# A change to a kernel

A Trainium2 kernel in Tile for eight cores. Each change is traced through the code before it is run; then its result is given, and at the end why.

## The inputs

From the reference program:

~~~python
kernel_name = 'mk_macaron_d1_jaxref_r4_38c966'
~~~

The reference program's inputs, by name, type and shape, before any split over the cores:

~~~text
L0_attn_x: bfloat16 [4, 512, 512]
L0_attn_w_in: bfloat16 [2560, 512]
L0_attn_w_out: bfloat16 [512, 512]
L0_ffn_switch_w: bfloat16 [8, 262144]
L0_ffn_switch_b: bfloat16 [8]
L0_ffn_w1: bfloat16 [8, 32, 32]
L0_ffn_b1: bfloat16 [8, 32]
L0_ffn_w2: bfloat16 [8, 32, 32]
L0_ffn_b2: bfloat16 [8, 32]
L0_ffn_w3: bfloat16 [512, 512]
L0_ffn_b3: bfloat16 [512]
~~~

## The kernel

This version passes the check below.

~~~python
import ml_dtypes
import numpy as np
import concourse.bass as bass
from concourse import mybir
from concourse.libnrt import (
    TRN2_NUM_CORES_PER_NODE as NODE,
    PhysicalAddress,
    get_dma_mask_from_physical,
    logical_to_physical_core_id,
)
BF = mybir.dt.bfloat16
F32 = mybir.dt.float32
U32 = mybir.dt.uint32
I32 = mybir.dt.int32
OP = mybir.AluOpType
AF = mybir.ActivationFunctionType
AX = mybir.AxisListType
GROUPS = [list(range(8))]
LN_EPS = 1e-5
RMS_EPS = 1.1920928955078125e-07
def input_shard_spec():
    return {}
def _constants():
    p = np.arange(128)
    ident = np.eye(128)
    same = (p[:, None] % 32 == p[None, :] % 32)
    spread = np.stack([same & (p[:, None] // 32 == c) for c in range(4)], 1).astype(np.float32)
    diag = (p[:, None] % 32 == np.arange(32)[None, :]).astype(np.float32)
    heads = np.zeros((128, 4, 32))
    for j in range(4):
        heads[p, j, 4 * j + p // 32] = 1.0
    cb = np.concatenate(
        [ident, 2 * ident, diag, heads.reshape(128, 128), spread.reshape(128, 512)], 1
    ).astype(ml_dtypes.bfloat16)
    headsT = np.tile(heads.transpose(2, 1, 0).reshape(32, 512), (4, 1)).astype(ml_dtypes.bfloat16)
    batch = (p[:, None] // 32 == np.arange(4)[None, :]).astype(np.float32)
    odd = np.broadcast_to(np.array([[0.0, 1.0]]), (128, 2))
    cf = np.concatenate([ident, batch, odd], 1).astype(np.float32)
    return cb, headsT, cf
def kernel(tc, ins, outs):
    ET = mybir.EngineType
    with tc.manual_schedule(engines={ET.PE, ET.DVE, ET.Activation, ET.SP, ET.Pool}):
        _body(tc, ins, outs)
def _body(tc, ins, outs):
    ET = mybir.EngineType
    nc = tc.nc
    x = ins["L0_attn_x"]
    w_in, w_out = ins["L0_attn_w_in"], ins["L0_attn_w_out"]
    sw, sb = ins["L0_ffn_switch_w"], ins["L0_ffn_switch_b"]
    w1, b1 = ins["L0_ffn_w1"], ins["L0_ffn_b1"]
    w2, b2 = ins["L0_ffn_w2"], ins["L0_ffn_b2"]
    w3, b3 = ins["L0_ffn_w3"], ins["L0_ffn_b3"]
    out = outs[0]
    cb_np, headsT_np, cf_np = _constants()
    cb_d = nc.inline_tensor(cb_np, name="c_bf")
    headsT_d = nc.inline_tensor(headsT_np, name="c_headsT")
    cf_d = nc.inline_tensor(cf_np, name="c_f32")
    with tc.sbuf_pool(name="c", bufs=1) as cp, tc.sbuf_pool(name="w", bufs=2) as wp, tc.psum_pool(
        name="ps", bufs=4
    ) as pp, tc.psum_pool(name="acc", bufs=3) as ap_, tc.psum_pool(name="dm", bufs=1) as dp:
        def ps(dt=F32, shape=(128, 512)):
            return pp.tile(list(shape), dt, name="ps", tag="ps")
        def acc():
            return ap_.tile([128, 512], F32, name="acc", tag="acc")
        zb = cp.tile([128, 512], BF, name="zb")
        nc.vector.memset(zb[:], 0.0)
        dum = dp.tile([128, 512], F32, name="dum")
        def keep_warm(n):
            for _ in range(n):
                nc.tensor.matmul(dum[:], zb[:, 0:128], zb[:], start=True, stop=True)
        mhalf = cp.tile([128, 8], F32, name="mhalf")
        nc.gpsimd.memset(mhalf[:], -0.5)
        econst = cp.tile([128, 8], F32, name="econst")
        nc.gpsimd.memset(econst[:], float(np.e))
        warm = cp.tile([128, 1], F32, name="warm")
        nc.gpsimd.tensor_tensor(warm[:], econst[:, 0:1], mhalf[:, 0:1], OP.pow)
        sw3 = sw[:, :].rearrange("e (s d) -> s e d", d=512)
        xs = [cp.tile([128, 2, 256], BF, name="xs%d" % g) for g in range(2)]
        ws = cp.tile([128, 8, 256], BF, name="ws")
        cf = cp.tile([128, 134], F32, name="cf")
        xr = cp.tile([128, 2, 512], BF, name="xr")
        W = cp.tile([128, 2, 8, 512], BF, name="W")
        def after(i, what):
            tc.add_manual_dep(
                i.ins, what.ins.name, mybir.DependencyInfo(mybir.DependencyClass.Sync, mybir.DependencyReason.DATA),
                reason="loads start behind an exchange")
        x_rows = x[:, :, :].rearrange("b s d -> (b s) d")
        for arm in tc.SwitchCoreId([ET.SP, ET.Activation], n=NODE):
            r = arm.logical % 8
            for g, eng in enumerate((nc.sync, nc.scalar)):
                eng.dma_start(
                    out=xs[g][:],
                    in_=x[2 * g : 2 * g + 2, r * 64 : r * 64 + 64, :].rearrange("b s (h d) -> (s h) b d", h=2))
            nc.sync.dma_start(out=cf[:], in_=cf_d[:, :])
            for h, eng in enumerate((nc.sync, nc.scalar)):
                eng.dma_start(
                    out=ws[:, 4 * h : 4 * h + 4],
                    in_=sw3[r * 64 : r * 64 + 64, 4 * h : 4 * h + 4, :].rearrange("s e (h d) -> (s h) e d", h=2))
            nc.sync.dma_start(out=xr[:], in_=x_rows[r * 256 : r * 256 + 256, :].rearrange("(t p) d -> p t d", p=128))
        nc.scalar.preload_act_table(AF.Sqrt)
        half_sp = nc.sync.partition_id() % 2
        pid = nc.vector.partition_id()
        slot = (pid // 2) * 2
        half = pid % 2
        wn = cp.tile([128, 2, 2, 32], BF, name="wn")
        nc.gpsimd.dma_start(out=wn[:, 0], in_=w1[:, :, :].rearrange("(c e) f d -> (e f) c d", c=2))
        nc.gpsimd.dma_start(out=wn[:, 1], in_=w2[:, :, :].rearrange("(c e) f d -> (e f) c d", c=2))
        rows = cp.tile([1, 2568], BF, name="rows")
        for w, b in enumerate((b1, b2)):
            nc.gpsimd.dma_start(
                out=rows[:, w * 1024 : w * 1024 + 1024].rearrange("o (e h f) -> o e h f", e=8, h=4),
                in_=b[None, :, None, :].broadcast_to([1, 8, 4, 32]))
        C = cp.tile([128, 928], BF, name="C")
        nc.gpsimd.dma_start(out=C[:], in_=cb_d[:, :])
        nc.gpsimd.dma_start(out=rows[:, 2048:2560], in_=b3[None, :])
        nc.gpsimd.dma_start(out=rows[:, 2560:2568], in_=sb[None, :])
        headsT = cp.tile([128, 4, 128], BF, name="headsT")
        nc.gpsimd.dma_start(out=headsT[:].rearrange("p a b -> p (a b)"), in_=headsT_d[:, :])
        b3row, sbrow = rows[:, 2048:2560], rows[:, 2560:2568]
        idents = cp.tile([128, 2, 128], F32, name="idents")
        for i, f in enumerate((0.5, 2.0)):
            nc.gpsimd.tensor_scalar(idents[:, i], cf[:, 0:128], f, None, OP.mult)
        identh, identd = idents[:, 0], idents[:, 1]
        identb = cp.tile([128, 128], BF, name="identb")
        nc.gpsimd.tensor_scalar(identb[:], cf[:, 0:128], 0.5, None, OP.mult)
        headsQ = cp.tile([128, 4, 4, 128], BF, name="headsQ")
        ident, ident2, DG = C[:, 0:128], C[:, 128:256], C[:, 256:288]
        HEADS = C[:, 288:416].rearrange("p (j h) -> p j h", j=4)
        SPREAD = C[:, 416:928].rearrange("p (e m) -> p e m", e=4)
        W1all = cp.tile([128, 8, 4, 32], BF, name="W1all")
        nc.vector.memset(W1all[:], 0.0)
        W2all = cp.tile([128, 8, 32], BF, name="W2all")
        ball = cp.tile([128, 2, 8], F32, name="ball")
        epst = cp.tile([128, 1], F32, name="epst")
        nc.vector.memset(epst[:], LN_EPS)
        ones1 = cp.tile([1, 128], BF, name="ones1")
        nc.vector.memset(ones1[:], 1.0)
        ones2 = cp.tile([128, 128], BF, name="ones2")
        nc.gpsimd.memset(ones2[:], 1.0)
        onesf = cp.tile([128, 128], F32, name="onesf")
        nc.vector.memset(onesf[:], 1.0)
        every = [cp.tile([128, 8, 512], BF, name="every%d" % t) for t in range(2)]
        def diag_logits(pst, nm):
            msk = wp.tile([128, 8, 32], F32, name="msk" + nm)
            nc.vector.tensor_tensor(
                msk[:], pst.rearrange("p (e m) -> p e m", e=8), DG[:, None, :].broadcast_to([128, 8, 32]), OP.mult)
            part = wp.tile([128, 8], F32, name="part" + nm)
            nc.vector.reduce_sum(part[:], msk[:], AX.X)
            return part
        class Exchange:
            def __init__(self, dst):
                self.dst = dst
                self.cm = tc.collective(replica_groups=GROUPS, shared_outs=[dst], sems=1)
                self.cc = self.cm.__enter__()
            def send(self, src):
                (recv,) = self.cc.sems
                inc = self.cc.remote_dma_broadcast_einops(self.dst, src, remote_sem=recv, repeat="R p f -> S p R f")
                self.cc.wait_inc(recv, inc, acquire=[self.dst])
                self.cm.__exit__(None, None, None)
        def transpose_token_tile(src, dst, t, ev):
            pt = ps(BF, (128, 4, 128))
            for j in range(4):
                nc.tensor.transpose(pt[:, j, :], src[:, j * 128 : (j + 1) * 128], ident)
            ev(dst[:, t], pt[:])
        def layernorms(srcs, dst, keep, st, nm, fill, then):
            mv = wp.tile([128, 2, 2], F32, name="mv" + nm)
            rs = wp.tile([128, 2], F32, name="rs" + nm)
            for t in range(2):
                w = 512 // len(srcs[t])
                for i, src in enumerate(srcs[t]):
                    nc.vector.bn_stats(st[:, t, 6 * i : 6 * i + 6], src[:, 0:w])
                    nc.scalar.copy(keep[:, t, w * i : w * i + w], src[:, 0:w])
                nc.vector.bn_aggr(mv[:, t, :], st[:, t, :])
                nc.gpsimd.tensor_tensor(rs[:, t : t + 1], mv[:, t, 1:2], mhalf[:, 0:1], OP.pow)
            fill()
            for t in range(2):
                nc.vector.tensor_scalar(dst[:, t], keep[:, t], mv[:, t, 0:1], rs[:, t : t + 1], OP.subtract, OP.mult)
                then(t)
        RW = cp.tile([128, 2, 64], BF, name="RW")
        exs = [cp.tile([128, 8], F32, name="ex%d" % i) for i in range(2)]
        never = "max_index over 8 values"
        def ffn(L, xT, fin_acc, nm, ex, early, cut, w3s=None):
            top = wp.tile([128, 8], F32, name="top" + nm)
            idx = wp.tile([128, 8], U32, name="idx" + nm)
            nc.vector.max(top[:], L[:])
            nc.vector.max_index(idx[:], top[:], L[:])
            dl = wp.tile([128, 7], F32, name="dl" + nm)
            nc.vector.tensor_scalar(dl[:], top[:, 1:8], top[:, 0:1], None, OP.subtract)
            nc.gpsimd.tensor_tensor(ex[:, 1:8], econst[:, 1:8], dl[:], OP.pow)
            early()
            def expert(k, engines):
                return nc.values_load(
                    idx[0:1, k : k + 1], engines=engines, min_val=0, max_val=7, skip_runtime_bounds_check_because=never)
            H = wp.tile([128, 2, 2, 512], BF, name="H" + nm)
            z = wp.tile([128, 2, 512], BF, name="z" + nm)
            W2 = wp.tile([128, 2, 32], BF, name="W2" + nm)
            ei, ev = [], [expert(k, [ET.DVE]) for k in range(2)]
            for t in range(2):
                for k in range(2):
                    hp = ps()
                    if t == 0:
                        ei.append(expert(k, [ET.PE, ET.Activation]))
                    nc.tensor.matmul(
                        hp[:], W1all[:, bass.ds(ei[k], 1)].rearrange("p o h f -> p (o h f)"),
                        xT[:, t].rearrange("p j m -> p (j m)"), start=True, stop=True)
                    nc.scalar.activation(H[:, t, k], hp[:], AF.Gelu, bias=ball[:, 0, bass.ds(ei[k], 1)])
            w2 = [W2all[:, bass.ds(e, 1), :].rearrange("p o d -> p (o d)") for e in ev]
            nc.vector.tensor_copy(W2[:, 0], w2[0])
            nc.vector.tensor_scalar(W2[:, 1], w2[1], ex[:, 1:2], None, OP.mult)
            sm = wp.tile([128, 1], F32, name="sm" + nm)
            nc.vector.reduce_sum(sm[:], ex[:], AX.X)
            b2s = wp.tile([128, 1], F32, name="b2s" + nm)
            nc.vector.scalar_tensor_tensor(
                b2s[:], ball[:, 1, bass.ds(ev[1], 1)], ex[:, 1:2], ball[:, 1, bass.ds(ev[0], 1)], OP.mult, OP.add)
            rsm = wp.tile([128, 1], F32, name="rsm" + nm)
            nc.vector.reciprocal(rsm[:], sm[:])
            b2g = wp.tile([128, 1], F32, name="b2g" + nm)
            nc.vector.tensor_tensor(b2g[:], b2s[:], rsm[:], OP.mult)
            xb = wp.tile([128, 2, 512], BF, name="xb" + nm)
            b2b = wp.tile([128, 128], BF, name="b2b" + nm)
            if w3s is not None:
                nc.vector.tensor_scalar(b2b[:], ones2[:], b2g[:], None, OP.mult)
            o = [None, None]
            def experts_out(t, k):
                if k == 0:
                    o[t] = ps()
                for h in range(4):
                    g = slice(32 * h, 32 * h + 32)
                    nc.tensor.matmul(
                        o[t][g, :], W2[g, k], H[g, t, k], start=(k == 0), stop=(k == 1), tile_position=(32 * h, 32 * h))
            def residual(t):
                add = xT[:, t].rearrange("p j m -> p (j m)")
                if w3s is None:
                    nc.vector.tensor_scalar(xb[:, t], add, b2g[:], None, OP.add)
                    add = xb[:, t]
                for q in range(2):
                    m = slice(256 * q, 256 * q + 256)
                    nc.vector.scalar_tensor_tensor(z[:, t, m], o[t][:, m], rsm[:], add[:, m], OP.mult, OP.add)
            def bias2(t, lo, hi):
                nc.tensor.matmul(fin_acc[t, lo][:, 0 : hi - lo], b2b[:], w3s[:, lo:hi], start=False, stop=False)
            def project(t, lo, hi):
                for j in range(4):
                    nc.tensor.matmul(
                        fin_acc[t, lo][:, 0 : hi - lo], z[:, t, j * 128 : (j + 1) * 128], w3T[:, j, lo:hi],
                        start=False, stop=(j == 3))
            if w3s is None:
                for t in range(2):
                    for k in range(2):
                        experts_out(t, k)
                    residual(t)
                for c in cut:
                    project(*c)
            else:
                for k in range(2):
                    experts_out(0, k)
                residual(0)
                experts_out(1, 0)
                for c in cut[:2]:
                    bias2(*c)
                for c in cut[:2]:
                    project(*c)
                experts_out(1, 1)
                residual(1)
                for c in cut[2:]:
                    bias2(*c)
                for c in cut[2:]:
                    project(*c)
        ev1 = cp.tile([128, 8, 8], F32, name="ev1")
        ex1 = Exchange(ev1[:])
        keep_warm(14)
        st2 = cp.tile([128, 4, 2, 6], F32, name="st2")
        mvs = cp.tile([128, 4, 2], F32, name="mvs")
        sds = cp.tile([128, 4], F32, name="sds")
        rss = cp.tile([128, 4], F32, name="rss")
        nbs = cp.tile([128, 1], F32, name="nbs")
        xsn = cp.tile([128, 4, 256], BF, name="xsn")
        P = [slice(0, 2), slice(2, 4)]
        def half_stats(b):
            nc.vector.bn_stats(st2[:, b, 0, :], xs[b // 2][:, b % 2, :])
        def other_half(g):
            nc.vector.stream_shuffle(st2[:, P[g], 1, :], st2[:, P[g], 0, :], [p ^ 1 for p in range(32)])
        def deviations(g):
            for b in range(4)[P[g]]:
                nc.vector.bn_aggr(mvs[:, b, :], st2[:, b].rearrange("p h s -> p (h s)"))
            nc.scalar.activation(sds[:, P[g]], mvs[:, P[g], 1], AF.Sqrt, bias=epst[:])
        def inverse(g):
            nc.vector.reciprocal(rss[:, P[g]], sds[:, P[g]])
        def normalise_batch(b):
            nc.vector.tensor_scalar(xsn[:, b, :], xs[b // 2][:, b % 2, :], mvs[:, b, 0:1], rss[:, b : b + 1], OP.subtract, OP.mult)
        for b in range(3):
            half_stats(b)
        other_half(0)
        half_stats(3)
        deviations(0)
        other_half(1)
        deviations(1)
        inverse(0)
        BSEL = cp.tile([128, 128], F32, name="BSEL")
        nc.vector.tensor_scalar(BSEL[:], onesf[:], cf[:, bass.ds(128 + pid // 2, 1)], None, OP.mult)
        nbs_i = nc.vector.scalar_tensor_tensor(nbs[:], mvs[:, 1, 0:1], -1.0, rss[:, 1:2], OP.mult, OP.mult)
        after(nc.sync.dma_start(out=W[:, 0, 0:4], in_=sw3[bass.ds(half_sp * 256, 128), 0:4, :]), nbs_i)
        nc.scalar.activation(xsn[:, 1, :], xs[0][:, 1, :], AF.Identity, bias=nbs[:], scale=rss[:, 1:2])
        normalise_batch(0)
        inverse(1)
        nc.vector.transpose(out=RW[:, 0, 0:32], in_=wn[:, 0, 0, :])
        for b in (2, 3):
            normalise_batch(b)
        nc.vector.transpose(out=RW[:, 0, 32:64], in_=wn[:, 1, 0, :])
        nc.vector.transpose(out=RW[:, 1, 0:32], in_=wn[:, 0, 1, :])
        nc.vector.transpose(out=RW[:, 1, 32:64], in_=wn[:, 1, 1, :])
        lps = ps()
        for dc in range(8):
            for b in range(4):
                nc.tensor.matmul(
                    lps[32 * b : 32 * b + 32, 0:256], xsn[:, b, dc * 32 : dc * 32 + 32], ws[:, :, dc * 32 : dc * 32 + 32],
                    start=(dc == 0), stop=(dc == 7), tile_position=(0, 32 * b))
        wps = ps(F32, (128, 8, 64))
        for e in range(8):
            nc.tensor.matmul(wps[:, e], SPREAD[:, e % 4], RW[:, e // 4, :], start=True, stop=True)
        for h in range(4):
            nc.scalar.copy(W1all[32 * h : 32 * h + 32, :, h, :], wps[32 * h : 32 * h + 32, :, 0:32])
        nc.scalar.copy(W2all[:], wps[:, :, 32:64])
        bps = ps()
        for e in range(16):
            nc.tensor.matmul(bps[:, e : e + 1], rows[:, e * 128 : e * 128 + 128], ones1[:, 0:1], start=True, stop=True)
        cut1 = [(0, 0, 512), (1, 0, 256), (1, 256, 512)]
        a1 = {}
        for t, lo, hi in cut1:
            a1[t, lo] = acc()
            nc.tensor.matmul(a1[t, lo][:, 0 : hi - lo], ident2, xr[:, t, lo:hi], start=True, stop=False)
            nc.tensor.matmul(a1[t, lo][:, 0 : hi - lo], ones1[:], b3row[:, lo:hi], start=False, stop=False)
        sto = cp.tile([128, 2, 6], F32, name="sto")
        mvo = cp.tile([128, 2, 2], F32, name="mvo")
        nc.vector.bn_stats(sto[:, 0, :], xr[:, 0, :])
        part1 = diag_logits(lps[:, 0:256], "1")
        ex1.send(part1[:])
        sbpad = cp.tile([1, 8, 8], BF, name="sbpad")
        nc.gpsimd.memset(sbpad[:], 0.0)
        for r in range(0, 8, 2):
            nc.gpsimd.tensor_copy(sbpad[:, r, :], sbrow)
        dz = cp.tile([128, 4, 256], F32, name="dz")
        nc.gpsimd.memset(dz[:], 0.0)
        Tt = cp.tile([128, 4, 4], F32, name="Tt")
        nc.gpsimd.memset(Tt[:], 1e-6)
        tt = cp.tile([128, 4, 3], F32, name="tt")
        two = cp.tile([128, 1], F32, name="two")
        nc.gpsimd.memset(two[:], 2.0)
        for e in exs:
            nc.gpsimd.memset(e[:, 0:1], 1.0)
        lst = [cp.tile([128, 2, 18], F32, name="lst%d" % i) for i in range(2)]
        for i, e in enumerate((4 * LN_EPS, LN_EPS)):
            nc.gpsimd.memset(lst[i][:], 0.0)
            nc.gpsimd.memset(lst[i][:, :, 14:15], 512 * e)
        nc.vector.bn_stats(sto[:, 1, :], xr[:, 1, :])
        for t in range(2):
            nc.vector.bn_aggr(mvo[:, t, :], sto[:, t, :])
        nc.vector.tensor_copy(ball[:], bps[:, 0:16].rearrange("p (w e) -> p w e", w=2))
        sdo = cp.tile([128, 2], F32, name="sdo")
        nc.scalar.activation(sdo[:], mvo[:, :, 1], AF.Sqrt, bias=epst[:])
        rso = cp.tile([128, 2], F32, name="rso")
        nc.vector.reciprocal(rso[:], sdo[:])
        xn = cp.tile([128, 2, 512], BF, name="xn")
        xT = cp.tile([128, 2, 4, 128], BF, name="xTa")
        nc.scalar.preload_act_table_set("gelu_and_others")
        def normalise(t):
            nc.vector.tensor_scalar(xn[:, t], xr[:, t], mvo[:, t, 0:1], rso[:, t : t + 1], OP.subtract, OP.mult)
        normalise(0)
        normalise(1)
        l1 = ps()
        nc.tensor.matmul(l1[:, 64:72], ones1[:], sbrow, start=True, stop=True)
        nc.tensor.matmul(l1[:, 0:64], BSEL[:], ev1[:].rearrange("p r e -> p (r e)"), start=True, stop=True)
        xT_ev = []
        for t in range(2):
            transpose_token_tile(xn[:, t], xT, t, lambda o, i: xT_ev.append((o, i)))
        nc.scalar.copy(*xT_ev[0])
        keep_warm(2)
        L1 = wp.tile([128, 8], F32, name="L1")
        e1_done = nc.vector.reduce_sum(L1[:], l1[:, 0:72].rearrange("p (r e) -> p e r", e=8), AX.X)
        w3T = cp.tile([128, 4, 512], BF, name="w3T")
        after(nc.sync.dma_start_transpose(out=w3T[:], in_=w3[:, :]), e1_done)
        winT = cp.tile([128, 5, 4, 512], BF, name="winT")
        for n in (3, 1, 2, 0, 4):
            after(nc.sync.dma_start_transpose(out=winT[:, n], in_=w_in[n * 512 : (n + 1) * 512, :]), e1_done)
        woT = cp.tile([128, 4, 512], BF, name="woT")
        after(nc.sync.dma_start_transpose(out=woT[:], in_=w_out[:, :]), e1_done)
        for e in range(4, 16, 2):
            nc.sync.dma_start(
                out=W[:, e // 8, e % 8 : e % 8 + 2], in_=sw3[bass.ds(half_sp * 256 + e // 8 * 128, 128), e % 8 : e % 8 + 2, :])
        x1T_ev = []
        ffn(L1, xT, a1, "1", exs[0], lambda: nc.vector.tensor_copy(*xT_ev[1]), cut1)
        nc.scalar.preload_act_table_set("sigmoid_and_others")
        xn2 = cp.tile([128, 2, 512], BF, name="xn2")
        x2T = cp.tile([128, 2, 4, 128], BF, name="x2T")
        x1 = cp.tile([128, 2, 512], F32, name="x1")
        a2 = {}
        def inject2(lo, hi):
            nc.tensor.matmul(a2[0, 0][:, lo:hi], identh, x1[:, 0, lo:hi], start=(lo == 0), stop=False)
        def inject2_first():
            keep_warm(2)
            a2[0, 0] = acc()
            inject2(0, 256)
            inject2(256, 384)
        def normalised2(t):
            transpose_token_tile(xn2[:, t], x2T, t, nc.vector.tensor_copy if t else nc.scalar.copy)
            if t == 0:
                inject2(384, 512)
        layernorms(
            [[a1[0, 0]], [a1[1, 0], a1[1, 256]]], xn2, x1, lst[0], "b", inject2_first, normalised2)
        xh = cp.tile([128, 2, 512], BF, name="xh")
        nc.gpsimd.tensor_copy(xh[:, 0], x1[:, 1])
        nc.gpsimd.tensor_tensor(xh[:, 1], x1[:, 1], xh[:, 0], OP.subtract)
        w3p = cp.tile([128, 2, 512], F32, name="w3p")
        w3s = cp.tile([128, 512], BF, name="w3s")
        for i in range(2):
            nc.gpsimd.tensor_tensor(w3p[:, i], w3T[:, 2 * i], w3T[:, 2 * i + 1], OP.add)
        nc.gpsimd.tensor_tensor(w3s[:], w3p[:, 0], w3p[:, 1], OP.add)
        def pair(n, h):
            b = ps(F32, (128, 2, 256))
            for jj in range(2):
                j = 2 * h + jj
                for d in range(4):
                    nc.tensor.matmul(
                        b[:, jj], winT[:, n, d, j * 128 : (j + 1) * 128], x2T[:, :, d, :], start=(d == 0), stop=(d == 3))
            return b
        def big(dt, nm):
            return cp.tile([128, 4, 256], dt, name=nm)
        aa = big(F32, "aa")
        kk, vv, kv = big(BF, "kk"), big(BF, "vv"), big(BF, "kv")
        qq, sq, gt, ng = big(BF, "qq"), big(BF, "sq"), big(BF, "gt"), big(BF, "ng")
        Pc, Pf, uu, hh = big(BF, "Pc"), big(BF, "Pf"), big(BF, "uu"), big(BF, "hh")
        gq, vg, yy = big(BF, "gq"), big(BF, "vg"), big(BF, "yy")
        S = [slice(0, 2), slice(2, 4)]
        fl = "p j m -> p (j m)"
        ch = "p j (c s) -> p (j c) s"
        evc = cp.tile([128, 8, 4], F32, name="evc")
        ms = cp.tile([128, 64], F32, name="ms")
        yb = cp.tile([128, 64], F32, name="yb")
        ybu = cp.tile([128, 64], I32, name="ybu")
        t2 = cp.tile([128, 64], F32, name="t2")
        rib = cp.tile([128, 64], BF, name="rib")
        ssp = ps()
        def rsqrt_pieces():
            yield nc.vector.tensor_scalar(ms[:], ssp[:, 0:64], 1.0 / 32, RMS_EPS, OP.mult, OP.add)
            yield nc.vector.tensor_scalar(ybu[:], ms[:].bitcast(I32), 1, None, OP.logical_shift_right)
            yield nc.vector.tensor_scalar(yb[:].bitcast(I32), ybu[:], -1.0, float(0x5F3759DF), OP.mult, OP.add)
            for it in range(2):
                yield nc.vector.tensor_tensor(t2[:], yb[:], yb[:], OP.mult)
                yield nc.vector.scalar_tensor_tensor(t2[:], t2[:], -0.5, ms[:], OP.mult, OP.mult)
                dst = yb[:] if it < 1 else rib[:]
                yield nc.vector.scalar_tensor_tensor(dst, t2[:], 1.5, yb[:], OP.add, OP.mult)
        rsq = rsqrt_pieces()
        def p_a(h):
            pa = pair(3, h)
            nc.scalar.activation(aa[:, S[h]], pa[:], AF.Sigmoid, bias=two[:])
        def p_a_first():
            pa = [ps(F32, (128, 256)) for _ in range(2)]
            for t in range(2):
                for j in range(2):
                    for d in range(4):
                        nc.tensor.matmul(
                            pa[j][:, t * 128 : t * 128 + 128], winT[:, 3, d, j * 128 : (j + 1) * 128], x2T[:, t, d, :],
                            start=(d == 0), stop=(d == 3))
            for j in range(2):
                nc.scalar.activation(aa[:, j], pa[j][:], AF.Sigmoid, bias=two[:])
        def prefix(sl):
            nc.vector.tensor_scalar(aa[:, sl], aa[:, sl], 0.6, 0.9995, OP.max, OP.min)
            nc.vector.tensor_scalar(
                dz[:, sl].rearrange(ch, c=4)[:, :, 0], aa[:, sl].rearrange(ch, c=4)[:, :, 0], 1e6, None, OP.mult)
            nc.vector.tensor_tensor_scan(
                Pc[:, sl].rearrange(fl), aa[:, sl].rearrange(fl), dz[:, sl].rearrange(fl), 0.0, OP.mult, OP.max)
        def full_prefix(h):
            tot = Pc[:, S[h]].rearrange("p j (c s) -> p j c s", c=4)[:, :, 0:3, 63]
            nc.gpsimd.tensor_scalar(tt[:, S[h]], tot, 1e-6, None, OP.mult)
            for c in range(3):
                nc.gpsimd.tensor_tensor(Tt[:, S[h], c + 1], Tt[:, S[h], c], tt[:, S[h], c], OP.mult)
            nc.gpsimd.tensor_tensor(
                Pf[:, S[h]].rearrange("p j (c s) -> p j c s", c=4), Pc[:, S[h]].rearrange("p j (c s) -> p j c s", c=4),
                Tt[:, S[h], :, None].broadcast_to([128, 2, 4, 64]), OP.mult)
        def head_sums():
            for t in range(4):
                for j in range(4):
                    nc.tensor.matmul(
                        ssp[t * 32 : t * 32 + 32, 0:64], HEADS[:, j, :], sq[:, j, t * 64 : (t + 1) * 64],
                        start=(j == 0), stop=(j == 3), tile_position=(0, t * 32))
        def p_kv(h):
            pk = pair(1, h)
            nc.scalar.activation(kk[:, S[h]], pk[:], AF.Tanh)
            pv = pair(2, h)
            nc.scalar.copy(vv[:, S[h]], pv[:])
        def p_q(h):
            pq = pair(0, h)
            nc.scalar.activation(sq[:, S[h]], pq[:], AF.Square)
            nc.scalar.copy(qq[:, S[h]], pq[:])
        def kv_product(h):
            nc.vector.tensor_tensor(kv[:, S[h]], kk[:, S[h]], vv[:, S[h]], OP.mult)
        def update(j):
            nc.vector.scalar_tensor_tensor(uu[:, j], Pc[:, j], 1.0, kv[:, j], OP.min, OP.mult)
        def scan(j):
            nc.vector.tensor_tensor_scan(hh[:, j], aa[:, j], uu[:, j], 0.0, OP.mult, OP.add)
        for g in range(4):
            nc.vector.tensor_scalar(headsQ[:, g], headsT[:], cf[:, 128 + g : 129 + g], None, OP.mult)
        p_a_first()
        p_a(1)
        for j in range(2):
            prefix(slice(j, j + 1))
        p_kv(0)
        prefix(S[1])
        kv_product(0)
        p_q(0)
        full_prefix(0)
        full_prefix(1)
        nc.gpsimd.tensor_copy(evc[:, 0, 0:1], winT[:, 4, 0, 0:1])
        nc.gpsimd.tensor_copy(evc[:, 0, 0:1], woT[:, 0, 0:1])
        ex2 = Exchange(evc[:])
        for j in range(2):
            update(j)
            scan(j)
        p_q(1)
        pk = pair(1, 1)
        nc.scalar.activation(kk[:, S[1]], pk[:], AF.Tanh)
        head_sums()
        for j in range(2, 4):
            pv = ps(F32, (128, 256))
            for d in range(4):
                nc.tensor.matmul(
                    pv[:], winT[:, 2, d, j * 128 : (j + 1) * 128], x2T[:, :, d, :], start=(d == 0), stop=(d == 3))
            nc.scalar.copy(vv[:, j], pv[:])
        def weight(j):
            nc.vector.scalar_tensor_tensor(kv[:, j], Pc[:, j], 1.0, kk[:, j], OP.min, OP.mult)
        next(rsq)
        next(rsq)
        weight(2)
        next(rsq)
        weight(3)
        next(rsq)
        nc.vector.tensor_tensor(uu[:, 2], kv[:, 2], vv[:, 2], OP.mult)
        next(rsq)
        nc.vector.tensor_tensor(uu[:, 3], kv[:, 3], vv[:, 3], OP.mult)
        next(rsq)
        scan(2)
        scan(3)
        nc.gpsimd.tensor_tensor(t2[:], yb[:], yb[:], OP.mult)
        nc.gpsimd.tensor_tensor(t2[:], t2[:], ms[:], OP.mult)
        nc.gpsimd.tensor_scalar(t2[:], t2[:], -0.5, 1.5, OP.mult, OP.add)
        nc.gpsimd.tensor_tensor(rib[:], t2[:], yb[:], OP.mult)
        hl = cp.tile([128, 4], F32, name="hl")
        nc.vector.tensor_copy(hl[:], hh[:, :, 255])
        a2[1, 0], a2[1, 256] = acc(), acc()
        def inject2_half(i):
            m = slice(256 * i, 256 * i + 256)
            for part in range(2):
                nc.tensor.matmul(a2[1, 256 * i][:, 0:256], identb[:], xh[:, part, m], start=(part == 0), stop=False)
        def p_g(h):
            pg = pair(4, h)
            nc.scalar.activation(ng[:, S[h]], pg[:], AF.Sigmoid, scale=-1.0)
            nc.scalar.activation(gt[:, S[h]], pg[:], AF.Sigmoid)
        p_g(0)
        nc.vector.tensor_tensor(vg[:, S[0]], vv[:, S[0]], ng[:, S[0]], OP.mult)
        nc.gpsimd.tensor_tensor(qq[:, S[0]], qq[:, S[0]], gt[:, S[0]], OP.mult)
        p_g(1)
        ex2.send(hl[:])
        for i in range(2):
            inject2_half(i)
        rpb = cp.tile([128, 2, 4, 128], BF, name="rpb")
        def wo(src, t, js, stop=False):
            for lo, hi in ((0, 256), (256, 512)) if t else ((0, 512),):
                for j in js:
                    nc.tensor.matmul(
                        a2[t, lo][:, 0 : hi - lo], src[:, j, t * 128 : (t + 1) * 128], woT[:, j, lo:hi],
                        start=False, stop=(stop and j == 3))
        def v_out(h):
            for t in range(2):
                wo(vg, t, (2 * h, 2 * h + 1))
        T = [slice(0, 128), slice(128, 256)]
        car = cp.tile([128, 4], F32, name="car")
        def q_gate(eng, t, js):
            eng.tensor_tensor(gq[:, js, T[t]], qq[:, js, T[t]], rpb[:, t, js], OP.mult)
        def carried(t, j):
            nc.scalar.activation(Pf[:, j, T[t]], Pf[:, j, T[t]], AF.Copy, scale=car[:, j : j + 1])
        def add_carry(t, js):
            nc.vector.tensor_tensor(hh[:, js, T[t]], hh[:, js, T[t]], Pf[:, js, T[t]], OP.add)
        def product(t, js):
            nc.vector.tensor_tensor(yy[:, js, T[t]], hh[:, js, T[t]], gq[:, js, T[t]], OP.mult)
        nc.gpsimd.tensor_tensor(qq[:, S[1]], qq[:, S[1]], gt[:, S[1]], OP.mult)
        nc.vector.tensor_tensor(vg[:, S[1]], vv[:, S[1]], ng[:, S[1]], OP.mult)
        nc.vector.tensor_scalar(
            car[:], evc[:, bass.ds(slot, 1), :].rearrange("p o f -> p (o f)"), cf[:, bass.ds(132 + half, 1)], None, OP.mult)
        def fused_carry(j):
            nc.vector.scalar_tensor_tensor(
                hh[:, j, T[0]], Pf[:, j, T[0]], car[:, j : j + 1], hh[:, j, T[0]], OP.mult, OP.add)
        fused_carry(0)
        fused_carry(1)
        for t in range(2):
            rp = ps(F32, (128, 4, 128))
            for g in range(2 * t, 2 * t + 2):
                for j in range(4):
                    nc.tensor.matmul(
                        rp[:, j, 64 * (g % 2) : 64 * (g % 2) + 64], headsQ[:, g, j, :], rib[:], start=True, stop=True)
            nc.scalar.copy(rpb[:, t], rp[:])
        v_out(0)
        v_out(1)
        q_gate(nc.gpsimd, 1, slice(0, 4))
        q_gate(nc.vector, 0, S[0])
        fused_carry(2)
        product(0, S[0])
        fused_carry(3)
        q_gate(nc.vector, 0, S[1])
        product(0, S[1])
        for j in range(4):
            carried(1, j)
        nc.scalar.preload_act_table_set("gelu_and_others")
        for h in range(2):
            add_carry(1, S[h])
        for h in range(2):
            product(1, S[h])
        for t in range(2):
            wo(yy, t, range(4), True)
        xn3 = cp.tile([128, 2, 512], BF, name="xn3")
        x2 = cp.tile([128, 2, 512], F32, name="x2")
        lp2 = ps()
        def logits2(t):
            for dc in range(16):
                q = dc % 4
                nc.tensor.matmul(
                    lp2[32 * q : 32 * q + 32, 0:256], xn3[:, t, dc * 32 : dc * 32 + 32], W[:, t, :, dc * 32 : dc * 32 + 32],
                    start=(t == 0 and dc < 4), stop=(t == 1 and dc >= 12), tile_position=(0, 32 * q))
        ev2 = cp.tile([128, 8, 8], F32, name="ev2")
        ex3 = Exchange(ev2[:])
        a3 = {}
        def inject3():
            a3[0, 0] = acc()
            nc.tensor.matmul(a3[0, 0][:, 0:256], ones1[:], b3row[:, 0:256], start=True, stop=False)
            nc.tensor.matmul(a3[0, 0][:, 0:256], identd, x2[:, 0, 0:256], start=False, stop=False)
        layernorms([[a2[0, 0]], [a2[1, 0], a2[1, 256]]], xn3, x2, lst[1], "c", inject3, logits2)
        part2 = diag_logits(lp2[:, 0:256], "2")
        ex3.send(part2[:])
        l2 = ps()
        nc.tensor.matmul(l2[:, 0:64], ones1[:], sbpad[:].rearrange("p r e -> p (r e)"), start=True, stop=False)
        x3T = cp.tile([128, 2, 4, 128], BF, name="x3T")
        for t in range(2):
            transpose_token_tile(xn3[:, t], x3T, t, nc.scalar.copy)
        for lo in (0, 256):
            a3[1, lo] = acc()
            nc.tensor.matmul(a3[1, lo][:, 0:256], identd, x2[:, 1, lo : lo + 256], start=True, stop=False)
        nc.tensor.matmul(l2[:, 0:64], onesf[:], ev2[:].rearrange("p r e -> p (r e)"), start=False, stop=True)
        for lo in (0, 256):
            nc.tensor.matmul(a3[1, lo][:, 0:256], ones1[:], b3row[:, lo : lo + 256], start=False, stop=False)
        a3[0, 256] = dp.tile([128, 512], F32, name="dum")
        nc.tensor.matmul(a3[0, 256][:, 0:256], ones1[:], b3row[:, 256:512], start=True, stop=False)
        nc.tensor.matmul(a3[0, 256][:, 0:256], identd, x2[:, 0, 256:512], start=False, stop=False)
        L2 = wp.tile([128, 8], F32, name="L2")
        nc.vector.reduce_sum(
            L2[:], l2[:, 0:64].rearrange("p (r e) -> p r e", e=8)[:, bass.ds(slot, 2), :].rearrange("p r e -> p e r"), AX.X)
        cut = [(0, 0, 256), (0, 256, 512), (1, 0, 256), (1, 256, 512)]
        ffn(L2, x3T, a3, "2", exs[1], lambda: None, cut, w3s)
        fin = cp.tile([128, 2, 512], BF, name="fin")
        for t, lo, hi in cut:
            if (t, lo) == (1, 0):
                nc.vector.tensor_scalar(fin[:, t, lo:hi], a3[t, lo][:, 0 : hi - lo], 0.5, None, OP.mult)
            else:
                nc.scalar.activation(fin[:, t, lo:hi], a3[t, lo][:, 0 : hi - lo], AF.Copy, scale=0.5)
        o_rows = out[:, :, :].rearrange("b s d -> (b s) d").rearrange("(r t p) d -> t p r d", t=2, p=128)
        r23, r56, r7 = slice(2, 4), slice(5, 7), slice(7, 8)
        r14 = slice(1, 5, 3)
        groups = [[slice(1, 3), slice(4, 7), slice(3, 8, 4)], [r14, r23, slice(5, 8)], [r14, r23, r56, r7]]
        first_sem = [0, 3, 6]
        piece = [(0, 0, 256), (0, 256, 512), (1, 0, 512)]
        def sends(rank):
            if rank < 5:
                return [(min(i, 2), *c) for i, c in enumerate(cut)]
            return [(i, *c) for i, c in enumerate(piece)]
        with tc.collective(replica_groups=GROUPS, shared_outs=[e[:] for e in every], sems=10) as cc:
            for arm in tc.SwitchCoreId([ET.Pool, ET.SP, ET.Activation], n=NODE):
                rank = arm.logical % 8
                to = logical_to_physical_core_id(arm.logical - rank, arm.node_id_4, trn_type="TRN2")
                pa = PhysicalAddress.from_phys(to)
                if rank:
                    mask = get_dma_mask_from_physical(arm.pa.phys, to)
                    for c, t, lo, hi in sends(rank):
                        g = [rank in range(8)[rs] for rs in groups[c]].index(True)
                        cc.remote_dma(
                            every[t][:, rank, lo:hi], fin[:, t, lo:hi], remote_sem=cc.sems[first_sem[c] + g],
                            pid=pa.pnc, routing_id=pa.rid, dma_engine_mask=mask)
                else:
                    cc.wait_entry_barrier(synchronizes=[])
                    for c, (t, lo, hi) in enumerate(piece):
                        for g, rs in enumerate(groups[c]):
                            n = sum(
                                bin(get_dma_mask_from_physical(
                                    logical_to_physical_core_id(arm.logical + r, arm.node_id_4, trn_type="TRN2"), to)).count("1")
                                for r in range(8)[rs] for send in sends(r) if send[0] == c)
                            cc.wait_inc(cc.sems[first_sem[c] + g], n, acquire=[every[t][:, rs, lo:hi]])
                    def store(c, g=None):
                        t, lo, hi = piece[c]
                        if g is None:
                            nc.sync.dma_start(out=o_rows[t, :, 0, :], in_=fin[:, t])
                        else:
                            rs = groups[c][g]
                            nc.sync.dma_start(out=o_rows[t, :, rs, lo:hi], in_=every[t][:, rs, lo:hi])
                    for what in (
                            (0,), (0, 0), (0, 1), (1, 0), (0, 2), (1, 1), (2,), (1, 2), (2, 0), (2, 1), (2, 2), (2, 3)):
                        store(*what)
~~~

## The check

Each version is built for the chip and then run in the instruction-level simulator with its race detector on. The run must end, and the outputs must be finite and agree with the reference within bounds. A version can fail by a data race, a semaphore race, a deadlock, NaN or inf, wrong values, a read of memory that it has not written, or a refusal by the build. The simulator fills memory that was never written with NaN and refuses most reads of bytes that still belong to an earlier tile. Tile gives a tile its slot at its first write; tiles of one tag take their slots in the order in which the code first writes them, while other ready work may be reordered; a deadlock over slots is found when the kernel is built.

## Change 1, to the kernel above

~~~diff
--- before.py
+++ after.py
@@ -581,15 +581,8 @@
             nc.vector.tensor_tensor(hh[:, js, T[t]], hh[:, js, T[t]], Pf[:, js, T[t]], OP.add)
         def product(t, js):
             nc.vector.tensor_tensor(yy[:, js, T[t]], hh[:, js, T[t]], gq[:, js, T[t]], OP.mult)
-        nc.gpsimd.tensor_tensor(qq[:, S[1]], qq[:, S[1]], gt[:, S[1]], OP.mult)
         nc.vector.tensor_tensor(vg[:, S[1]], vv[:, S[1]], ng[:, S[1]], OP.mult)
-        nc.vector.tensor_scalar(
-            car[:], evc[:, bass.ds(slot, 1), :].rearrange("p o f -> p (o f)"), cf[:, bass.ds(132 + half, 1)], None, OP.mult)
-        def fused_carry(j):
-            nc.vector.scalar_tensor_tensor(
-                hh[:, j, T[0]], Pf[:, j, T[0]], car[:, j : j + 1], hh[:, j, T[0]], OP.mult, OP.add)
-        fused_carry(0)
-        fused_carry(1)
+        nc.vector.tensor_tensor(qq[:, S[1]], qq[:, S[1]], gt[:, S[1]], OP.mult)
         for t in range(2):
             rp = ps(F32, (128, 4, 128))
             for g in range(2 * t, 2 * t + 2):
@@ -599,19 +592,25 @@
             nc.scalar.copy(rpb[:, t], rp[:])
         v_out(0)
         v_out(1)
+        nc.vector.tensor_scalar(
+            car[:], evc[:, bass.ds(slot, 1), :].rearrange("p o f -> p (o f)"), cf[:, bass.ds(132 + half, 1)], None, OP.mult)
+        def fused_carry(j):
+            nc.vector.scalar_tensor_tensor(
+                hh[:, j, T[0]], Pf[:, j, T[0]], car[:, j : j + 1], hh[:, j, T[0]], OP.mult, OP.add)
+        q_gate(nc.vector, 0, slice(0, 4))
+        fused_carry(0)
+        fused_carry(1)
         q_gate(nc.gpsimd, 1, slice(0, 4))
-        q_gate(nc.vector, 0, S[0])
-        fused_carry(2)
-        product(0, S[0])
-        fused_carry(3)
-        q_gate(nc.vector, 0, S[1])
-        product(0, S[1])
+        for j in range(2, 4):
+            carried(0, j)
         for j in range(4):
             carried(1, j)
         nc.scalar.preload_act_table_set("gelu_and_others")
+        product(0, S[0])
+        add_carry(0, S[1])
+        product(0, S[1])
         for h in range(2):
             add_carry(1, S[h])
-        for h in range(2):
             product(1, S[h])
         for t in range(2):
             wo(yy, t, range(4), True)
~~~

### Trace

1. The hunks, in order.
 - Hunk 1a: the `qq[:, S[1]]` times `gt[:, S[1]]` product moves from `nc.gpsimd` to `nc.vector`, after the `vg[:, S[1]]` product. Buffers: `qq`, `gt`, SBUF bf16.
 - Hunk 1b: the write of `car`, the definition of `fused_carry`, and `fused_carry(0)`, `fused_carry(1)` leave the place before the `rp` loop.
 - Hunk 2a: `car`, `fused_carry` reappear after `v_out(1)`; `q_gate(nc.vector, 0, slice(0, 4))` replaces two half gates and comes before `fused_carry(0)`.
 - Hunk 2b: `fused_carry(2)` and `(3)` become `carried(0, 2)`, `carried(0, 3)` on ScalarE plus `add_carry(0, S[1])` on VectorE.
 - Hunk 2c: the products for t=0 come after the table preload; the t=1 add and product are interleaved per h. No pool tag, PSUM tile or semaphore count is touched.

2. Names. `carried`, `add_carry`, `product`, `q_gate`, `T` and `car` are all defined above hunk 1's first changed line, as the context shows `add_carry` and `product`. `car` is created by `cp.tile` before, and its first write now stands after `v_out(1)`, ahead of `fused_carry(0)` and every `carried`. Every read follows a write in program order.

3. The `qq` move. `qq[:, S[1]]` was written by `p_q(1)`'s ScalarE copy; `gt[:, S[1]]` by `p_g(1)`. Readers are `q_gate(nc.vector, 0, slice(0, 4))` and `q_gate(nc.gpsimd, 1, slice(0, 4))`, both later. Does the Pool read now lack an order? Tile tracks the RAW across engines and emits the semaphore; `manual_schedule` fixes order, while dependencies are still derived, as no explicit waits exist for the other operations either. `S[0]` stays on Pool: the vector gate over j 0..3 reads that Pool result, a cross-engine dependency that `q_gate(nc.vector, 0, S[0])` had before. In-place SBUF bf16 multiply with identical patterns is legal on VectorE.

4. Values for t=0. For j=0: hh = Pf*car + hh in place, then yy = hh*gq. For j=2: `carried(0, 2)` writes Pf[:, 2, 0:128] = Pf*car in bf16, and `add_carry(0, S[1])` adds Pf to hh over j 2..3. Is Pf scaled twice? `fused_carry` runs only for j=0,1 at T[0], `carried(0, j)` only for j=2,3 at T[0], and `carried(1, j)` for j=0..3 at T[1]. Each region is scaled exactly once. The added bf16 rounding of Pf*car is the same that t=1 already has.

5. Does anyone read unscaled `Pf` later? Pf's other accesses are `full_prefix`, earlier on Pool. No other reader appears. `hl` reads hh column 255 before all carries, so the exchange payload is unchanged.

6. Engine orders and deadlock. ScalarE queue: the two `rpb` copies, then `carried(0,2..3)`, `carried(1,0..3)`, preload, later copies. `carried` waits for `car` on VectorE. VectorE queue: vg product, qq product, `car` (waits for the exchange), `q_gate` t=0 over four j (waits for `rpb[:, 0]`), `fused_carry` 0 and 1, product(0, S[0]), add_carry(0, S[1]) waiting on `carried`. `rpb` depends on PE's `rp`, which needs `headsQ` and `rib`, the latter from Pool before the send. PE's `v_out(1)` needs vg[:, S[1]], which comes first on VectorE. No cycle: ScalarE's `rpb` copies precede `carried`, and `car` does not wait for ScalarE's `rpb` copies or for `carried`.

7. The exchange. `car` reads `evc[:, bass.ds(slot, 1)]`; the wait with `acquire=[self.dst]` is traced in `ex2.send(hl[:])`, earlier. Does moving the reader later let anything overwrite `evc`? `ex3` writes `ev2`, a separate tile. The Pool dummy copies to `evc` precede `Exchange(evc[:])`. On whichever queue the wait sits, the read remains after it.

8. Activation tables. `carried` uses AF.Copy; the active set is "sigmoid_and_others", and the Trainium skill's ScalarE activation page says copy is filler in every set. The two extra Copy activations stand ahead of the preload, so no set changes.

9. Operands. `car[:, j:j+1]` is a [128,1] fp32 scale, as in `carried(1, j)`. `q_gate` over slice(0, 4) at T[0] has shapes [128,4,128] for `qq`, `gq`, `rpb[:, 0]`. `add_carry(0, S[1])` is [128,2,128]. All start at partition 0, so the quadrant hang on VectorE cannot arise.

10. The tail. `wo(yy, 0, range(4), True)` reads yy[:, 0..3, 0:128], written by product(0, S[0]) and product(0, S[1]). For t=1, h=0: add_carry then product on j 0..1; h=1: j 2..3. Each product follows its own add, and gq for T[1] comes from Pool's gate. Coverage of yy is complete: four j times two t.

11. Weighing. The riskiest new access is `add_carry(0, S[1])` on Pf just rewritten by ScalarE; it closes on `carried(0, j)` for j in 2..3 issuing before it in program order with the dependency tracked. A reordering with equal arithmetic remains, so a pass is forecast.

Verdict before the run: it passes the check (chance of passing: 93 in 100).

### Result

The version passed the check.

## Why change 1 passed

A near version read memory that it had not written, or went out of bounds:

~~~text
concourse.bass_interp.WorkerFailure: Worker process crashed during simulation: 2 (exit code 1), 3 (exit code 1), 4 (exit code 1), 5 (exit code 1), 6 (exit code 1), 7 (exit code 1), 8 (exit code 1)
Worker 2 raised RuntimeError: Attempt to read data for sbuf tensor rpb_1478 (id: 103) accessed memory that's uninitialized
(The other workers' errors are in this exception's `raised`, and on stderr.)
~~~

From that version to this one:

~~~diff
--- before.py
+++ after.py
@@ -584,12 +584,4 @@
         nc.vector.tensor_tensor(vg[:, S[1]], vv[:, S[1]], ng[:, S[1]], OP.mult)
         nc.vector.tensor_tensor(qq[:, S[1]], qq[:, S[1]], gt[:, S[1]], OP.mult)
-        nc.vector.tensor_scalar(
-            car[:], evc[:, bass.ds(slot, 1), :].rearrange("p o f -> p (o f)"), cf[:, bass.ds(132 + half, 1)], None, OP.mult)
-        def fused_carry(j):
-            nc.vector.scalar_tensor_tensor(
-                hh[:, j, T[0]], Pf[:, j, T[0]], car[:, j : j + 1], hh[:, j, T[0]], OP.mult, OP.add)
-        q_gate(nc.vector, 0, slice(0, 4))
-        fused_carry(0)
-        fused_carry(1)
         for t in range(2):
             rp = ps(F32, (128, 4, 128))
@@ -601,4 +593,12 @@
         v_out(0)
         v_out(1)
+        nc.vector.tensor_scalar(
+            car[:], evc[:, bass.ds(slot, 1), :].rearrange("p o f -> p (o f)"), cf[:, bass.ds(132 + half, 1)], None, OP.mult)
+        def fused_carry(j):
+            nc.vector.scalar_tensor_tensor(
+                hh[:, j, T[0]], Pf[:, j, T[0]], car[:, j : j + 1], hh[:, j, T[0]], OP.mult, OP.add)
+        q_gate(nc.vector, 0, slice(0, 4))
+        fused_carry(0)
+        fused_carry(1)
         q_gate(nc.gpsimd, 1, slice(0, 4))
         for j in range(2, 4):
~~~

The easiest place to break was the new gate `q_gate(nc.vector, 0, slice(0, 4))`, which reads all four j of `rpb[:, 0]`. The only writer of those bytes is `nc.scalar.copy(rpb[:, t], rp[:])` in the `for t in range(2)` loop. Tile derives a read-after-write dependency only from a write already traced. In this version the gate stands after `v_out(1)`, hence after the loop, so the copy is traced first and the gate waits for it.

The near version placed the `car` write, that gate and the two `fused_carry` calls before the loop. No write to `rpb` had then been traced, so nothing made the gate wait. Its run reports `sbuf tensor rpb_1478` "accessed memory that's uninitialized". The message does not name the instruction; the reader is this gate, the only read of `rpb` that the near version traces before the loop. The rule, write before read in traced order, follows from the message and the order of the code.

The other changes hold: `carried(0, j)` scales `Pf` at T[0] only for j 2 and 3, `fused_carry` takes j 0 and 1, and each `product` follows its adds.

The trace in hindsight. The forecast was right. Step 6 decided it for the risk that the near version shows, noting that the gate "waits for `rpb[:, 0]`"; steps 4 and 10 closed the arithmetic. Step 2 says "Every read follows a write in program order" after checking only names and `car`; the claim is true, but `rpb` was not checked there. Step 11 ranks `add_carry(0, S[1])` as riskiest, whereas the near version failed on `rpb`; that line was a real dependency too and is closed correctly. Step 11's "equal arithmetic" is false, and step 4 had already said otherwise: for j 2 and 3 at t=0, `carried` rounds Pf*car to bf16 before the add, where `fused_carry` wrote only the sum; the check's bounds admit the difference. The result settles the doubts about the queue cycle in step 6 and the exchange read in step 7, as far as the simulator shows; behaviour on a chip was not run.

To carry over. When a block of reads is moved across a loop that writes one of its operands, check for each operand that every write whose value the read needs is still traced above the read, since Tile orders a read only behind writes already traced.
